# Expert FFN pipeline: the last chunk's transpose back, gating and scatter of each expert moved one step later, with the next expert's gather moved too

A Trainium2 kernel in raw Bass, reviewed for correctness before it was run.

## The reference

~~~python
import numpy as np
import jax
import jax.numpy as jnp
def _softmax(x, axis=-1):
    return jax.nn.softmax(x, axis=axis)
def _gelu(x):
    return jax.nn.gelu(x, approximate=True)
def _silu(x):
    return jax.nn.silu(x)
def _sigmoid(x):
    return jax.nn.sigmoid(x)
def _layernorm(x, axis=-1, eps=1e-05):
    m = jnp.mean(x, axis=axis, keepdims=True)
    v = jnp.var(x, axis=axis, keepdims=True)
    return (x - m) / jnp.sqrt(v + eps)
def _scatter_add(tgt, idx, src, axis=0):
    return tgt.at[idx].add(src)
def _segment_sum(src, seg, n):
    return jax.ops.segment_sum(src, seg, n)
kernel_name = 'mk_vit_tower_cls_d1_tok_img1024_r4_669928'
def setup_inputs(seed: int=0):
    np.random.seed(seed)
    _w = jnp.asarray
    def _rec_inputs():
        import jax
        import jax.numpy as jnp
        _rk = jax.random.key(seed)
        x = -0.000392918 + 0.999932 * jax.random.normal(jax.random.fold_in(_rk, 1), (32, 256, 256, 1), jnp.float32)
        cls_tok = 0.02 * jax.random.normal(jax.random.fold_in(_rk, 5), (1, 1, 256), jnp.float32)
        return (x, cls_tok)
    x, cls_tok = _rec_inputs()
    def _L0_tok_setup():
        import jax, jax.numpy as jnp
        import numpy as np
        INV_SQRT2 = 0.7071067811865476
        LEVEL = 3
        def _split(x, axis):
            ax = axis % x.ndim
            sl0 = [slice(None)] * x.ndim
            sl0[ax] = slice(0, None, 2)
            sl1 = [slice(None)] * x.ndim
            sl1[ax] = slice(1, None, 2)
            x0, x1 = (x[tuple(sl0)], x[tuple(sl1)])
            return ((x0 + x1) * INV_SQRT2, (x0 - x1) * INV_SQRT2)
        def _merge(lo, hi, axis):
            ax = axis % lo.ndim
            e = (lo + hi) * INV_SQRT2
            o = (lo - hi) * INV_SQRT2
            s = jnp.stack([e, o], axis=ax + 1)
            shape = list(lo.shape)
            shape[ax] *= 2
            return s.reshape(shape)
        def _dwt2(x):
            lo, hi = _split(x, -1)
            a, h = _split(lo, -2)
            v, d = _split(hi, -2)
            return (a, h, v, d)
        def _idwt2(a, h, v, d):
            lo = _merge(a, h, -2)
            hi = _merge(v, d, -2)
            return _merge(lo, hi, -1)
        key = jax.random.key(seed)
        ks = jax.random.split(key, 8)
        B, H, W = (16, 256, 256)
        x = jax.random.normal(ks[0], (B, H, W, 1), dtype=jnp.float32)
        na = H // 8 * (W // 8)
        n2 = H // 4 * (W // 4)
        n1 = H // 2 * (W // 2)
        scale = 0.02
        Wa = jax.random.normal(ks[1], (na, 1), dtype=jnp.float32) * scale
        ba = jnp.zeros((1,), jnp.float32)
        Wd1 = jax.random.normal(ks[2], (3 * na, 3), dtype=jnp.float32) * scale
        bd1 = jnp.zeros((3,), jnp.float32)
        Wd2 = jax.random.normal(ks[3], (3 * n2, 3), dtype=jnp.float32) * scale
        bd2 = jnp.zeros((3,), jnp.float32)
        Wd3 = jax.random.normal(ks[4], (3 * n1, 3), dtype=jnp.float32) * scale
        bd3 = jnp.zeros((3,), jnp.float32)
        return {'x': x, 'Wa': Wa, 'ba': ba, 'Wd1': Wd1, 'bd1': bd1, 'Wd2': Wd2, 'bd2': bd2, 'Wd3': Wd3, 'bd3': bd3}
    _L0_tok_all = _L0_tok_setup()
    _L0_tok_in = {k: v for k, v in _L0_tok_all.items() if k in ('Wa', 'ba', 'Wd1', 'bd1', 'Wd2', 'bd2', 'Wd3', 'bd3')}
    del _L0_tok_all
    def _L0_attn_setup():
        import jax, jax.numpy as jnp
        import numpy as np
        INF = 1000000000.0
        D = 256
        key = jax.random.key(seed)
        k_enc, k_r = jax.random.split(key)
        encoding = jax.random.normal(k_enc, (8, 512, D), dtype=jnp.float32)
        R = jax.random.normal(k_r, (D, D), dtype=jnp.float32) / D
        return {'encoding': encoding, 'R': R}
    _L0_attn_all = _L0_attn_setup()
    _L0_attn_in = {k: v for k, v in _L0_attn_all.items() if k in ('R',)}
    del _L0_attn_all
    def _L0_ffn_setup():
        import jax, jax.numpy as jnp
        import numpy as np
        EMBED_DIM = 256
        MLP_RATIO = 4
        NUM_EXPERTS = 8
        CAPACITY = 1.0
        LN_EPS = 1e-05
        def _layernorm(y, gamma, beta):
            mu = jnp.mean(y, axis=-1, keepdims=True)
            var = jnp.mean(jnp.square(y - mu), axis=-1, keepdims=True)
            return (y - mu) * jax.lax.rsqrt(var + LN_EPS) * gamma + beta
        key = jax.random.key(seed)
        k0, k1, k2, k3, k4, k5 = jax.random.split(key, 6)
        d = EMBED_DIM
        dd = EMBED_DIM * MLP_RATIO
        n = NUM_EXPERTS
        x = jax.random.normal(k0, (4, 512, d), dtype=jnp.float32)
        gate_w = jax.random.normal(k1, (n, d), dtype=jnp.float32) * 0.02
        ln_gamma = jnp.ones((d,), dtype=jnp.float32)
        ln_beta = jnp.zeros((d,), dtype=jnp.float32)
        fc1s = jax.random.normal(k2, (n, dd, d), dtype=jnp.float32) * (1.0 / np.sqrt(d))
        b1s = jax.random.normal(k3, (n, dd), dtype=jnp.float32) * 0.02
        fc2s = jax.random.normal(k4, (n, d, dd), dtype=jnp.float32) * (1.0 / np.sqrt(dd))
        b2s = jax.random.normal(k5, (n, d), dtype=jnp.float32) * 0.02
        return {'x': x, 'gate_w': gate_w, 'ln_gamma': ln_gamma, 'ln_beta': ln_beta, 'fc1s': fc1s, 'b1s': b1s, 'fc2s': fc2s, 'b2s': b2s}
    _L0_ffn_all = _L0_ffn_setup()
    _L0_ffn_in = {k: v for k, v in _L0_ffn_all.items() if k in ('gate_w', 'ln_gamma', 'ln_beta', 'fc1s', 'b1s', 'fc2s', 'b2s')}
    del _L0_ffn_all
    return {'x': x, 'cls_tok': cls_tok, 'L0_tok_Wa': _L0_tok_in['Wa'], 'L0_tok_ba': _L0_tok_in['ba'], 'L0_tok_Wd1': _L0_tok_in['Wd1'], 'L0_tok_bd1': _L0_tok_in['bd1'], 'L0_tok_Wd2': _L0_tok_in['Wd2'], 'L0_tok_bd2': _L0_tok_in['bd2'], 'L0_tok_Wd3': _L0_tok_in['Wd3'], 'L0_tok_bd3': _L0_tok_in['bd3'], 'L0_attn_R': _L0_attn_in['R'], 'L0_ffn_gate_w': _L0_ffn_in['gate_w'], 'L0_ffn_ln_gamma': _L0_ffn_in['ln_gamma'], 'L0_ffn_ln_beta': _L0_ffn_in['ln_beta'], 'L0_ffn_fc1s': _L0_ffn_in['fc1s'], 'L0_ffn_b1s': _L0_ffn_in['b1s'], 'L0_ffn_fc2s': _L0_ffn_in['fc2s'], 'L0_ffn_b2s': _L0_ffn_in['b2s']}
def reference(x, cls_tok, L0_tok_Wa, L0_tok_ba, L0_tok_Wd1, L0_tok_bd1, L0_tok_Wd2, L0_tok_bd2, L0_tok_Wd3, L0_tok_bd3, L0_attn_R, L0_ffn_gate_w, L0_ffn_ln_gamma, L0_ffn_ln_beta, L0_ffn_fc1s, L0_ffn_b1s, L0_ffn_fc2s, L0_ffn_b2s):
    import jax
    import jax.numpy as jnp
    def _L0_tok_ref(x, Wa, ba, Wd1, bd1, Wd2, bd2, Wd3, bd3):
        import jax, jax.numpy as jnp
        import numpy as np
        INV_SQRT2 = 0.7071067811865476
        LEVEL = 3
        def _split(x, axis):
            ax = axis % x.ndim
            sl0 = [slice(None)] * x.ndim
            sl0[ax] = slice(0, None, 2)
            sl1 = [slice(None)] * x.ndim
            sl1[ax] = slice(1, None, 2)
            x0, x1 = (x[tuple(sl0)], x[tuple(sl1)])
            return ((x0 + x1) * INV_SQRT2, (x0 - x1) * INV_SQRT2)
        def _merge(lo, hi, axis):
            ax = axis % lo.ndim
            e = (lo + hi) * INV_SQRT2
            o = (lo - hi) * INV_SQRT2
            s = jnp.stack([e, o], axis=ax + 1)
            shape = list(lo.shape)
            shape[ax] *= 2
            return s.reshape(shape)
        def _dwt2(x):
            lo, hi = _split(x, -1)
            a, h = _split(lo, -2)
            v, d = _split(hi, -2)
            return (a, h, v, d)
        def _idwt2(a, h, v, d):
            lo = _merge(a, h, -2)
            hi = _merge(v, d, -2)
            return _merge(lo, hi, -1)
        img = x[..., 0]
        B = img.shape[0]
        details = []
        cur = img
        for _ in range(LEVEL):
            cur, h, v, d = _dwt2(cur)
            details.append((h, v, d))
        aw = jax.nn.sigmoid(cur.reshape(B, -1) @ Wa + ba)
        rec = cur * aw[:, :, None]
        det_params = [(Wd1, bd1), (Wd2, bd2), (Wd3, bd3)]
        for (h, v, d), (Wd, bd) in zip(reversed(details), det_params):
            flat = jnp.stack([h, v, d], axis=1).reshape(B, -1)
            w = jax.nn.softmax(flat @ Wd + bd, axis=-1)
            rec = _idwt2(rec, h * w[:, 0, None, None], v * w[:, 1, None, None], d * w[:, 2, None, None])
        return rec
    def _L0_attn_ref(encoding, R):
        import jax, jax.numpy as jnp
        import numpy as np
        INF = 1000000000.0
        D = 256
        b, n, d = encoding.shape
        encR = jnp.einsum('bnd,de->bne', encoding, R)
        scores = jnp.einsum('bnd,bmd->bnm', encR, encoding)
        mask = jnp.where(jnp.tril(jnp.ones((n, n), dtype=bool)), 0.0, -INF).astype(scores.dtype)
        A = jax.nn.softmax(scores + mask, axis=2)
        return jnp.einsum('bnm,bmd->bnd', A, encoding)
    def _L0_ffn_ref(x, gate_w, ln_gamma, ln_beta, fc1s, b1s, fc2s, b2s):
        import jax, jax.numpy as jnp
        import numpy as np
        EMBED_DIM = 256
        MLP_RATIO = 4
        NUM_EXPERTS = 8
        CAPACITY = 1.0
        LN_EPS = 1e-05
        def _layernorm(y, gamma, beta):
            mu = jnp.mean(y, axis=-1, keepdims=True)
            var = jnp.mean(jnp.square(y - mu), axis=-1, keepdims=True)
            return (y - mu) * jax.lax.rsqrt(var + LN_EPS) * gamma + beta
        og_shape = x.shape
        d = og_shape[-1]
        xf = x.reshape(-1, d)
        bs = xf.shape[0]
        n = gate_w.shape[0]
        k = int(bs * CAPACITY) // n
        scores = xf @ gate_w.T
        scores = (jnp.tanh(scores) + 1.0) * 0.5
        vals, idx = jax.lax.top_k(scores.T, k)
        kept_w = vals.T
        flat_idx = idx.T.reshape(-1)
        y = xf[flat_idx].reshape(k, n, d)
        y = _layernorm(y, ln_gamma, ln_beta)
        h = jnp.einsum('knd,nfd->knf', y, fc1s) + b1s
        h = jax.nn.gelu(h, approximate=True)
        o = jnp.einsum('knf,ndf->knd', h, fc2s) + b2s
        o = o * kept_w[:, :, None]
        out = xf.at[flat_idx].add(o.reshape(k * n, d))
        return out.reshape(og_shape)
    h = _L0_tok_ref(x, L0_tok_Wa, L0_tok_ba, L0_tok_Wd1, L0_tok_bd1, L0_tok_Wd2, L0_tok_bd2, L0_tok_Wd3, L0_tok_bd3)
    h = jnp.concatenate([jnp.broadcast_to(cls_tok, (h.shape[0], 1, h.shape[2])), h], axis=1)
    h = h + _L0_attn_ref(_layernorm(h, axis=-1), L0_attn_R)
    h = h + _L0_ffn_ref(_layernorm(h, axis=-1), L0_ffn_gate_w, L0_ffn_ln_gamma, L0_ffn_ln_beta, L0_ffn_fc1s, L0_ffn_b1s, L0_ffn_fc2s, L0_ffn_b2s)
    return h
_drawn_inputs = setup_inputs
def setup_inputs(seed=0):
    import zlib
    import numpy as np
    out = dict(_drawn_inputs(seed))
    spreads = {'L0_tok_bd1': (0.0, 0.1),
     'L0_tok_bd2': (0.0, 0.1),
     'L0_tok_bd3': (0.0, 0.1),
     'L0_ffn_ln_gamma': (1.0, 0.2),
     'L0_ffn_ln_beta': (0.0, 0.1)}
    factors = {'L0_ffn_b1s': 8.0, 'L0_ffn_b2s': 6.067}
    for name, (base, spread) in spreads.items():
        noise = np.random.default_rng([zlib.crc32(name.encode()), seed]).standard_normal(out[name].shape)
        drawn = base * np.exp(spread * noise) if base else spread * noise
        out[name] = jnp.asarray(drawn.astype(out[name].dtype))
    for name, factor in factors.items():
        out[name] = (out[name] * factor).astype(out[name].dtype)
    return out
~~~

## The kernel before

This version passed the check below.

Parts that the change does not touch are left out, as marked.

~~~python
from contextlib import ExitStack
import concourse.bass as bass
from concourse import mybir
ALU = mybir.AluOpType
ACT = mybir.ActivationFunctionType
AX_X = mybir.AxisListType.X
F32 = mybir.dt.float32
F32R = mybir.dt.float32r
BF16 = mybir.dt.bfloat16
F16 = mybir.dt.float16
I32 = mybir.dt.int32
P = 128
NB = 32
NH = 2
D = 256
NT = 257
NE = 8
NF = 1024
KTOK = NB * NT // NE
NJ = 10
CG = 8
DG = D + NE
LEAF = 4
SLOTS = [P] * 8 + [KTOK - 8 * P]
CHUNKS = [(0, 3), (3, 6), (6, 9)]
TAIL_W = sum(SLOTS[6:])
EPS = 1e-5
MASKED = -1.0e9
PARTS = ((0, 0), (0, 1), (1, 0))
TESTS = 13
BITS = 26
CONST = {}
_at = 0
for _name, _n in [("ident", P), ("fwd", P), ("inv", P), ("same", P), ("before", P), ("causal", P),
                  ("sign", 3), ("slot", 9), ("batch", 1), ("diag", CG), ("pick", NJ), ("spread", 4 * P),
                  ("owner", 5), ("rep1", P), ("rep2", P), ("rep3", 2 * P)]:
    CONST[_name] = (_at, _at + _n)
    _at += _n
NCONST = _at
def build_program(nc, x, cls_tok, Wa, ba, Wd1, bd1, Wd2, bd2, Wd3, bd3, R, gate_w, gate_wT, gamma, beta,
                  fc1T, b1, fc2T, b2, b2T, const, out, debug=None):
    ctx = ExitStack()
    with ctx:
        def sb(name, shape, dt=F32):
            return ctx.enter_context(nc.sbuf_tensor(name, shape, dt))
        def sem(name):
            return ctx.enter_context(nc.semaphore(name))
        rows = nc.dram_tensor("rows", [NB * NT, DG], F32).ap()
        out_rows = out.rearrange("b t d -> (b t) d")
        bank = [ctx.enter_context(nc.psum_tensor(f"bank{i}", [P, 512], F32)) for i in range(8)]
# ... lines 51 to 53 left out
        RB = [{1: [bank[3 * h + k][:, 0:384] for k in range(3)], 3: [bank[3 * h + k][:, 384:480] for k in range(3)],
               2: [bank[6][:, 0:192], bank[6][:, 192:384], bank[7][:, 0:192]]} for h in range(NH)]
        RA = [bank[3 * h][:, 480:512] for h in range(NH)]
        C = sb("C", [P, NCONST])
        def cst(name):
            return C[:, CONST[name][0]:CONST[name][1]]
        ident = cst("ident")
        identb = sb("identb", [P, P], BF16)
        causalb = sb("causalb", [P, P], BF16)
# ... lines 63 to 70 left out
        GL = sb("GL", [P, NB, NH, NE])
        GM = sb("GM", [P, NB, NH, NE])
        sd0 = sb("sd0", [P, NB, NH])
        dm = sb("dm", [P, NB, NH])
        GV = sb("GV", [P, NH, 2, 4, NB])
        V = sb("V", [P, 2, NT])
# ... lines 77 to 95 left out
        TB = sb("TB", [P, 2, NT + 3], BF16)
# ... lines 97 to 99 left out
        SM = sb("SM", [P, 9, 3])
# ... lines 101 to 106 left out
        b2b = [sb(f"b2b{i}", [P, D]) for i in range(2)]
        ot = [sb(f"ot{i}", [P, D]) for i in range(2)]
        bn0 = sb("bn0", [P, NH, 6])
        bn1 = sb("bn1", [P, NH, 6])
# ... lines 111 to 115 left out
        def sb(name, shape, dt=F32):
            return phase.enter_context(nc.sbuf_tensor(name, shape, dt))
        BIG = sb("BIG", [P, NB * NH * D])
        XS = BIG[:, :].rearrange("p (h g b c) -> p h g b c", h=NH, b=NB, c=CG)
        ARENA = sb("ARENA", [P, 10816])
        a = [0]
        def cut(n):
            a[0] += n
            assert a[0] <= 10816, a[0]
            return ARENA[:, a[0] - n:a[0]]
        WP = cut(NH * D * NJ).rearrange("p (h c j) -> p h c j", h=NH, c=D)
        bsum = [{lv: cut((D >> lv) * 3) for lv in (1, 2, 3)} for _ in range(NH)]
# ... lines 128 to 136 left out
        Q = [cut(NH * D).rearrange("p (h c) -> p h c", h=NH) for _ in range(2)]
        Ex = [cut(NH * DG).rearrange("p (h c) -> p h c", h=NH) for _ in range(4)]
        ERT = [cut(2 * D).rearrange("p (c t) -> p c t", c=2) for _ in range(2)]
        PTS = [cut(384) for _ in range(2)]
        U = [cut(NH * DG).rearrange("p (h c) -> p h c", h=NH) for _ in range(2)]
# ... lines 142 to 147 left out
        ET = [sb(f"ET{i}", [P, 2, NT]) for i in range(2)]
# ... lines 149 to 151 left out
        ST = [sb(f"ST{i}", [P, 16]) for i in range(2)]
# ... lines 153 to 158 left out
        TUG = sb("TUG", [P, NB, NH, NE])
        TEG = sb("TEG", [P, NB, NH, NE])
        TST = sb("TST", [P, NB + 4, 16])
        LM = sb("LM", [CG * NJ, NB, CG])
# ... lines 163 to 168 left out
        CX = sb("CX", [P, DG])
# ... lines 170 to 176 left out
        WH = [[ctx.enter_context(nc.sbuf_tensor(f"w{l}{'hl'[i]}{eh}", [P, k, n], F32R)) for i in range(2)]
              for l, k, n in ((1, 2, NF), (2, 8, D)) for eh in range(2)]
        w1s, w2s = WH[0:2], WH[2:4]
        hT = [[ctx.enter_context(nc.sbuf_tensor(f"h{'hl'[i]}{p}", [P, 8, 384], F32R)) for i in range(2)]
              for p in range(2)]
        yT = [None, None]
        yT[0] = ctx.enter_context(nc.sbuf_tensor("yh", [P, 2, 384], F32R))
        raw = ctx.enter_context(nc.sbuf_tensor("raw", [P, 2 * NF], F32))
        yT[1] = ctx.enter_context(nc.sbuf_tensor("yl", [P, 2, 384], F32R))
        yr = ctx.enter_context(nc.sbuf_tensor("yr", [P, 2, 384], F32))
        oT = ctx.enter_context(nc.sbuf_tensor("oT", [P, 2, TAIL_W], F32))
        hr = [ctx.enter_context(nc.sbuf_tensor(f"hr{i}", [P, 384], F32)) for i in range(2)]
        ob = [ctx.enter_context(nc.sbuf_tensor(f"ob{i}", [P, D], F32)) for i in range(3)]
        yg = [ctx.enter_context(nc.sbuf_tensor(f"yg{i}", [P, 9, DG], F32)) for i in range(2)]
        names = """ld_const ld_x0 ld_x1 ld_x2 ld_x3 ld_par ld_band0 ld_band1 ld_band2 ld_band3 ld_bias ld_cls cvt wp wp_part wp_v rep lg_mm lg_m lg_r z_mm z_c z_e bw_t bw_c w8_mm w8
# ... lines 192 to 194 left out
            gt_c gt_t gt_v vt_st vsp_t vsp thr tc cn tk_c tk_mm
            ohd smm smc ixc ixd wld bld0 bld1 whi wlo hhi hlo yhi yr gat00 gat01 gat02 gat10 gat11 gat12 yt_t yt hmm hact om oadd omul omt oev obk scat0 scat1 scat2 idc""".split()
        s = {n: sem(n) for n in names}
        def after(eng, name, count):
            if not isinstance(count, int) or count > 0:
                eng.wait_ge(s[name], count)
        def apart(eng):
            eng.nop(nofuse=True)
        LAG = 4
        UNROLL = 4
# ... lines 205 to 208 left out
        HEAD, TAIL = 4, 28
        def steps(eng, emit):
            def images(i, k, bounded):
                return [Step(i, k)] + [Step(i, k + d) if not bounded or 0 <= k + d < NB else None
                                       for d in range(1, -LAG - 1, -1)]
            for k in range(HEAD):
                emit(*images(0, k, True))
            with eng.Fori(HEAD // UNROLL, TAIL // UNROLL) as i:
                for k in range(UNROLL):
                    emit(*images(i, k, False))
            for k in range(TAIL, NB + LAG):
                emit(*images(0, k, True))
        class Job:
            def __init__(self, el, k):
                self.el, self.eh, self.c = el + k // 6, k // 3 % 2, k % 3
                self.q, self.j, self.p = self.el * 2 + self.eh, el * 6 + k, k % 2
                self.e = self.el + 4 * self.eh
                self.q_next = not (isinstance(self.q, int) and self.q == NE - 1)
                self.t0, self.t1 = CHUNKS[self.c]
                self.w = sum(SLOTS[self.t0:self.t1])
        def early(prev, tiles):
            return tiles[:max(0, len(tiles) - 3)] if prev else tiles
        def spread(tiles, at, steps_):
            return [tile for i, tile in enumerate(tiles) if (i + 1) * steps_ // (len(tiles) + 1) == at]
        def back_bank(t):
            return bank[4 + t % 2][:, 0:D] if t < 8 else bank[4][:, D:2 * D]
        def jobs(eng, emit):
            def one(el, k):
                if isinstance(el, int) and el == 0 and k < 3:
                    tiles = [[(3, t) for t in range(9)], [(6, t) for t in range(5)], [(6, t) for t in range(5, 9)]][k]
                else:
                    far = k // 3 * 3 + 6
                    tiles = [(far, t) for t in range(*((0, 2), (2, 5), (5, 9))[k % 3])]
                last = isinstance(el, int) and el == 3
                emit(Job(el, k - 1) if k or not isinstance(el, int) or el else None, Job(el, k),
                     Job(el, k + 1) if not last or k < 5 else None,
                     [(Job(el, f), t) for f, t in tiles if not last])
            for k in range(6):
                one(0, k)
            with eng.Fori(1, 3) as el:
                for k in range(6):
                    one(el, k)
            for k in range(6):
                one(3, k)
            emit(Job(3, 5), None, None, [])
        block = ctx.enter_context(nc.Block())
        @block.sync
        def _(sp):
# ... lines 257 to 284 left out
            def emit(_t, _nxt, _a, _b, _c, _d, m):
                if m:
                    dst = out_img[bass.ds(m.n, 1), D:].rearrange("b (h p d) -> p (b h) d", h=NH, p=P)
                    sp.wait_ge(s["base"], m.n + 1)
                    sp.dma_start(dst, Bs[m.p][:, :, :]).then_inc(s[f"base_st{m.p}"], 16)
                    dst = rows_img[bass.ds(m.n, 1), DG:].rearrange("b (h p d) -> p (b h) d", h=NH, p=P)[:, :, 0:D]
                    sp.wait_ge(s["yp"], m.n + 1)
                    sp.dma_start(dst, Yp[m.p][:, :, :]).then_inc(s[f"yp_st{m.p}"], 16)
            steps(sp, emit)
            def weights(el, eh, layer):
                q, e = el * 2 + eh, el + 4 * eh
                after(sp, "wlo", q * 2 + layer)
                if layer == 0:
                    sp.dma_start(raw[:, :], fc1T[bass.ds(e, 1), :, :].rearrange("e p c -> p (e c)"))\
                        .then_inc(s["wld"], 16)
                else:
                    sp.dma_start(raw[:, :], fc2T[bass.ds(e, 1), :, :].rearrange("e p c -> p (e c)"))\
                        .then_inc(s["wld"], 16)
                    after(sp, "oadd", (q - 1) * 6)
                    sp.dma_start(b2b[eh][:, :], b2[bass.ds(e, 1), :].partition_broadcast(P).rearrange("p e d -> p (e d)"))\
                        .then_inc(s[f"bld{eh}"], 16)
            sp.wait_ge(s["cls_g"], 1)
# ... lines 307 to 313 left out
            weights(0, 1, 1)
            with sp.Fori(1, 4) as el:
                for eh in range(2):
                    for layer in range(2):
                        weights(el, eh, layer)
            for r in range(3):
                sp.wait_ge(s[f"scat{r}"], 16 * 3 * NE)
        @block.gpsimd
        def _(po):
# ... lines 323 to 331 left out
            def columns(m):
                after(po, "xc", m.n)
                after(po, "z_done", m.n - 1)
                xv = XS[:, :, :, bass.ds(m.n, 1), :].rearrange("p h g b c -> p h g (b c)")
                x0, x1 = xv[:, :, :, 0::2], xv[:, :, :, 1::2]
                dst = Xc[m.p]
# ... lines 338 to 344 left out
                g.tensor_tensor(dst[:, :, 32:64], L2[:, :, 0::2], L2[:, :, 1::2], ALU.subtract).then_inc(s["xc"], 1)
            def emit(t, nxt, _a, b, _c, _d, m):
                if b:
                    after(po, "hcE", b.n - 1)
                po.wait_ge(s["var"], t.n + 1)
                g.tensor_tensor(ST[t.p][:, 8:14], A6[:, :], mhalf[:, :], ALU.pow).then_inc(s["pow"], 1)
                if nxt:
                    columns(nxt)
                po.wait_ge(s["pow"], t.n + 1)
                g.tensor_copy(TST[:, bass.ds(t.n, 1), :].rearrange("p b k -> p (b k)"), ST[t.p][:, :])\
                    .then_inc(s["tab"], 1)
            for q in range(4):
# ... lines 357 to 365 left out
            low(0, 0, 1)
            tok = bass.IndirectOffsetOnAxis
            def gather(job):
                eh = job.eh
                for t, m in enumerate(SLOTS):
                    po.wait_ge(s["ixd"], job.q * 9 + t + 1)
                    apart(po)
                    g.indirect_dma_start(out=yg[eh][0:m, t, :], out_offset=None, in_=rows,
                                         in_offset=tok(ap=idx[eh][0:m, t:t + 1], axis=0))\
                        .then_inc(s[f"gat{eh}{t // 3}"], 16)
                if not isinstance(job.q, int) or job.q > 1:
                    for r in range(3):
                        po.wait_ge(s[f"scat{r}"], (job.q - 1) * 48)
                apart(po)
                g.tensor_copy(sidx[eh][:, 0:8], idx[eh][:, 0:8])
                g.tensor_copy(sidx[eh][0:SLOTS[8], 8:9], idx[eh][0:SLOTS[8], 8:9]).then_inc(s["idc"], 1)
            def scatter(job):
                for t in range(job.t0, job.t1):
                    m = SLOTS[t]
                    po.wait_ge(s["omul"], job.q * 9 + t + 1)
                    if t == 0:
                        po.wait_ge(s["idc"], job.q + 1)
                        for r in range(3):
                            after(po, f"scat{r}", job.q * 48)
                    apart(po)
                    g.indirect_dma_start(out=out_rows, out_offset=tok(ap=sidx[job.eh][0:m, t:t + 1], axis=0),
                                         in_=ob[t % 3][0:m, :], in_offset=None, compute_op=ALU.add)\
                        .then_inc(s[f"scat{t % 3}"], 16)
            po.wait_ge(s["cls_st"], 48)
            for q in range(2):
                po.wait_ge(s[f"base_st{q}"], 16 * NB // 2)
                po.wait_ge(s[f"yp_st{q}"], 16 * NB // 2)
            po.wait_ge(s["vt_st"], 32)
            gather(Job(0, 0))
            def emit(prev, cur, nxt, _tiles):
                if prev:
                    scatter(prev)
                if nxt and cur.q_next and cur.c != 1:
                    low(1 - cur.eh, cur.q + 1, cur.c // 2)
                if cur and cur.c == 0 and cur.q_next:
                    gather(Job(cur.el, cur.eh * 3 + 3))
            jobs(po, emit)
        @block.scalar
        def _(act):
            act.dma_start(bandb[:, 0:1], ba.unsqueeze(0).partition_broadcast(NB).rearrange("p a b -> p (a b)"))\
                .then_inc(s["ld_bias"], 16)
            for q, b in ((1, bd1), (4, bd2), (7, bd3)):
                act.dma_start(bandb[:, q:q + 3], b.unsqueeze(0).partition_broadcast(NB)
                              .rearrange("p a b -> p (a b)")).then_inc(s["ld_bias"], 16)
            A = nc.scalar
            for h in range(NH):
                for n, levels in enumerate(((1, 3), (2,))):
                    act.wait_ge(s["rep"], 2 * h + n + 1)
                    for lv in levels:
                        last = A.activation(bsum[h][lv], RB[h][lv][1], ACT.Copy)
                    last.then_inc(s["wp_v"], 1)
            act.wait_ge(s["cls_d"], 3)
            A.activation(cgl[:, :], cgl[:, :], ACT.Tanh).then_inc(s["cls_a"], 1)
            act.wait_ge(s["z_c"], 3)
            A.activation(z2[:, 1:NJ], z2[:, 1:NJ], ACT.Exp)
            A.activation(z2[:, 0:1], zz[:, 0:1], ACT.Exp, scale=-1.0).then_inc(s["z_e"], 1)
            def emit(t, _nxt, _a, b, c, d, m):
                if d:
# ... lines 429 to 436 left out
                if c:
                    after(act, "sm", c.n - 1)
                    act.wait_ge(s["et"], c.n + 1)
                    A.activation(ET[c.p][:, :, 1:NT], Tb[:, :].rearrange("p (c t) -> p c t", c=2), ACT.Copy)\
                        .then_inc(s["et_ev"], 1)
                if d:
                    after(act, "av", d.n - 1)
                    act.wait_ge(s["pt"], d.n + 1)
                    A.activation(PTS[d.p][:, :], Pb[:, 0:384], ACT.Copy).then_inc(s["pt_ev"], 1)
                if b:
                    after(act, "h1", b.n - 3)
                    act.wait_ge(s["st0_b"], b.n + 1)
                    A.activation(hc[b.r][:, :, :], Hb[:, :].rearrange("p (h c) -> p h c", h=NH), ACT.Copy)
                if c:
                    act.wait_ge(s["er"], c.n + 1)
                    A.activation(ERT[c.p][:, :, :], Rb[:, :].rearrange("p (c t) -> p c t", c=2), ACT.Copy)\
                        .then_inc(s["er_ev"], 1)
                if b:
                    after(act, "av", b.n - 3)
                    act.wait_ge(s["nrm"], t.n + 1)
                    for h in range(NH):
                        last = A.activation(Ex[b.r][:, h, 0:D], Hb[:, h * D:(h + 1) * D], ACT.Identity,
                                            bias=N6[t.p][:, h:h + 1], scale=ST[t.p][:, 8 + h:9 + h])
                    last.then_inc(s["hcE"], 1)
                if m:
                    after(act, f"yp_st{m.p}", m.h * 16)
                    act.wait_ge(s["nrm"], t.n + 1)
                    for h in range(NH):
                        last = A.activation(Yp[m.p][:, h, :], H1[m.p][:, h, :], ACT.Identity,
                                            bias=N6[t.p][:, 4 + h:5 + h], scale=ST[t.p][:, 12 + h:13 + h])
                    last.then_inc(s["yp"], 1)
                    after(act, f"base_st{m.p}", m.h * 16)
                    for h in range(NH):
                        last = A.activation(Bs[m.p][:, h, :], H1[m.p][:, h, :], ACT.Identity,
                                            bias=N6[t.p][:, 2 + h:3 + h], scale=O1[t.p][:, h:h + 1])
                    last.then_inc(s["base"], 1)
            steps(act, emit)
            def high(eh, q, layer):
                hi = (w1s, w2s)[layer][eh][0]
                act.wait_ge(s["wld"], (q * 2 + layer + 1) * 16)
                A.activation(hi[:, :, :].rearrange("p a b -> p (a b)"), raw[:, :], ACT.Copy).then_inc(s["whi"], 1)
            def high_rows(job):
                act.wait_ge(s["yr"], job.j + 1)
                after(act, "hmm", job.j * 8)
                A.activation(yT[0][:, :, 0:job.w], yr[:, :, 0:job.w], ACT.Copy).then_inc(s["yhi"], 1)
            act.wait_ge(s["gt_c"], 6)
            A.activation(GM[:, :, :, :], GL[:, :, :, :], ACT.Tanh).then_inc(s["gt_t"], 1)
            def emit(prev, cur, nxt, _tiles):
                if cur:
                    for f in range(8):
                        n = cur.j * 8 + f + 1
                        after(act, "hlo", n - 2)
                        act.wait_ge(s["hmm"], n)
                        apart(act)
                        A.activation(hr[f % 2][:, 0:cur.w], Lb[f % 3][:, 0:cur.w], ACT.Gelu_apprx_tanh,
                                     bias=b1s[:, bass.ds(cur.e, 1), f]).then_inc(s["hact"], 1)
                        act.wait_ge(s["hact"], n)
                        A.activation(hT[cur.p][0][:, f, 0:cur.w], hr[f % 2][:, 0:cur.w], ACT.Copy)\
                            .then_inc(s["hhi"], 1)
                if nxt:
                    high_rows(nxt)
                if cur and cur.q_next and cur.c != 1:
                    high(1 - cur.eh, cur.q + 1, cur.c // 2)
                if prev:
                    for t in range(prev.t0, prev.t1):
                        m = SLOTS[t]
                        if prev.c < 2:
                            act.wait_ge(s["oadd"], prev.q * 6 + t + 1)
                            src = ot[t % 2][0:m, :]
                        else:
                            act.wait_ge(s["obk"], prev.q + 1)
                            src = back_bank(t)[0:m, :]
                        after(act, f"scat{t % 3}", (prev.q * 3 + t // 3) * 16)
                        apart(act)
                        A.activation(ob[t % 3][0:m, :], src, ACT.Copy,
                                     scale=yg[prev.eh][0:m, t, bass.ds(prev.e + D, 1)]).then_inc(s["omul"], 1)
            act.wait_ge(s["xc"], NB)
            high(0, 0, 0)
            high(0, 0, 1)
            act.wait_ge(s["ld_par"], 96)
            high_rows(Job(0, 0))
            jobs(act, emit)
        @block.tensor
        def _(pe):
            T = nc.tensor
            pe.wait_ge(s["ld_const"], 16)
            def repeat(lv, h, out_, k):
                r = D >> lv + 1
                if lv == 3:
                    w, src = cst("rep3")[0:32, h * P:(h + 1) * P], slice(0, 32)
                else:
                    w, src = cst(f"rep{lv}")[h * r:(h + 1) * r, :], slice(h * r, (h + 1) * r)
                return T.matmul(out_, w, (bandA[src, :] if k is None else band[lv][src, k, :]), start=True, stop=True)
            for h in range(NH):
                for lv in (1, 3):
                    if h == 0:
                        pe.wait_ge(s[f"ld_band{lv}"], 16)
# ... lines 534 to 538 left out
                if h == 0:
                    pe.wait_ge(s["ld_band2"], 16)
                else:
                    pe.wait_ge(s["wp"], 1)
                for k in range(3):
# ... lines 544 to 546 left out
            for h in range(NH):
                pe.wait_ge(s["wp"], h + 1)
                for c in range(ng):
                    if c % (ng // 2) == 0:
                        pe.wait_ge(s[f"ld_x{2 * h + c // (ng // 2)}"], 16)
                    last = T.matmul(Zb[0:CG * NJ, 0:NB * CG], WP[:, h, c * CG:(c + 1) * CG, :].rearrange("p c j -> p (c j)"),
                                    XS[:, h, c, :, :].rearrange("p b c -> p (b c)"),
                                    start=(h == 0 and c == 0), stop=(h == NH - 1 and c == ng - 1))
            last.then_inc(s["lg_mm"], 1)
            pe.wait_ge(s["cls_t"], 1)
            for c in range(2):
                last = T.transpose(Tb[:, c * P:(c + 1) * P], CX[:, c * P:(c + 1) * P], ident)
            last.then_inc(s["et0"], 1)
            pe.wait_ge(s["lg_r"], 1)
            T.matmul(Hb[0:NB, 0:NJ], lgr[:, :], cst("pick")[0:CG * NJ, :], start=True, stop=True).then_inc(s["z_mm"], 1)
            pe.wait_ge(s["bw_t"], 1)
            T.transpose(Hb[0:NJ, 32:32 + NB], bw[:, :], ident[0:NB, 0:NB]).then_inc(s["z_mm"], 1)
            pe.wait_ge(s["bw_c"], 1)
            for q in range(LEAF):
# ... lines 566 to 571 left out
            def emit(_t, _nxt, a, b, c, d, _m):
# ... lines 573 to 577 left out
                if c:
                    after(pe, "et_ev", c.n)
                    pe.wait_ge(s["hcE"], c.n + 1)
                    for j in range(2):
                        for h in range(NH):
                            last = T.transpose(Tb[:, j * D + h * P:j * D + (h + 1) * P],
                                               Ex[c.r][:, h, j * P:(j + 1) * P], ident)
                    last.then_inc(s["et"], 1)
                if a:
# ... lines 587 to 590 left out
                if d:
# ... lines 592 to 594 left out
                    for q, c0 in enumerate((1, 130, 258)):
                        last = T.transpose(Pb[:, q * P:(q + 1) * P], Pr[d.p][:, c0:c0 + P], ident)
                    last.then_inc(s["pt"], 1)
                if c:
# ... lines 599 to 629 left out
            for h in range(NH):
                for eh in range(2):
                    q = 2 * h + eh
                    last = T.transpose(bank[0][:, q * P:(q + 1) * P],
                                       GV[:, h, eh, :, :].rearrange("p e b -> p (e b)"), ident)
            last.then_inc(s["vsp"], 1)
            with pe.Fori(0, BITS // TESTS) as i:
# ... lines 637 to 639 left out
            pe.wait_ge(s["tk_c"], 1)
            T.matmul(bank[2][:, 0:2], cst("same"), cgt[:, :], start=True, stop=True)
            T.matmul(bank[3][:, 0:2], cst("before"), tot[:, :], start=True, stop=True).then_inc(s["tk_mm"], 1)
            pe.wait_ge(s["tk_c"], 2)
            T.matmul(bank[4][:, 0:2], cst("before"), tot[:, :], start=True, stop=True).then_inc(s["tk_mm"], 1)
            def place(job, t):
                n, m = job.q * 9 + t, SLOTS[t]
                if t == 0:
                    pe.wait_ge(s["ohd"], job.q + 1)
                after(pe, "smc", n)
                T.matmul(bank[7][0:m, 0:NT + 3], oh[:, t * P:t * P + m], TB[:, job.eh, :], start=True,
                         stop=True).then_inc(s["smm"], 1)
            def turn(job):
                after(pe, "yt", job.j)
                pe.wait_ge(s[f"gat{job.eh}{job.c}"], 48 * (job.el + 1))
                for d in range(2):
                    for t in range(job.t0, job.t1):
                        m, at = SLOTS[t], (t - job.t0) * P
                        last = T.transpose(bank[2 + d][:, at:at + m], yg[job.eh][0:m, t, d * P:(d + 1) * P],
                                           ident[0:m, 0:m])
                last.then_inc(s["yt_t"], 1)
            def emit(prev, cur, nxt, tiles):
                if cur:
                    if cur.c == 0:
                        pe.wait_ge(s["wlo"], cur.q * 2 + 1)
                    pe.wait_ge(s["yt"], cur.j + 1)
                    for f in range(8):
                        after(pe, "hact", cur.j * 8 + max(0, f - 2))
                        for n, (d, i, k) in enumerate((d, i, k) for d in range(2) for i, k in PARTS):
                            last = T.matmul(Lb[f % 3][:, 0:cur.w], w1s[cur.eh][i][:, d, f * P:(f + 1) * P],
                                            yT[k][:, d, 0:cur.w], start=(n == 0), stop=(n == 5))
                        last.then_inc(s["hmm"], 1)
                        for tile in spread(early(prev, tiles), f, 8):
                            place(*tile)
                if nxt:
                    turn(nxt)
                if prev:
                    if prev.c == 0:
                        pe.wait_ge(s["wlo"], prev.q * 2 + 2)
                    pe.wait_ge(s["hlo"], (prev.j + 1) * 8)
                    for t in range(prev.t0, prev.t1) if prev.c < 2 else ():
                        at = (t - prev.t0) * P
                        after(pe, "oadd", prev.q * 6 + t - 1)
                        if t < 2:
                            after(pe, "omul", prev.q * 9)
                        for n, (f, i, k) in enumerate((f, i, k) for f in range(8) for i, k in PARTS):
                            last = T.matmul(bank[4 + t % 2][:, 0:D], hT[prev.p][i][:, f, at:at + P],
                                            w2s[prev.eh][k][:, f, :], start=(n == 0), stop=(n == 23))
                        last.then_inc(s["om"], 1)
                        for tile in spread(tiles[-3:], t - prev.t0, 3):
                            place(*tile)
                    if prev.c == 2:
                        for d in range(2):
                            after(pe, "oadd", prev.q * 6 + 5 + d)
                            for n, (f, i, k) in enumerate((f, i, k) for f in range(8) for i, k in PARTS):
                                last = T.matmul(bank[4 + d][:, 0:TAIL_W], w2s[prev.eh][i][:, f, d * P:(d + 1) * P],
                                                hT[prev.p][k][:, f, 0:TAIL_W], start=(n == 0), stop=(n == 23))
                            last.then_inc(s["omt"], 1)
                            for tile in spread(tiles, d, 2):
                                place(*tile)
                        pe.wait_ge(s["oev"], prev.q * 2 + 2)
                        for d in range(2):
                            for t in range(prev.t0, prev.t1):
                                m, at = SLOTS[t], (t - prev.t0) * P
                                last = T.transpose(back_bank(t)[0:m, d * P:(d + 1) * P], oT[:, d, at:at + m], ident)
                        last.then_inc(s["obk"], 1)
            pe.wait_ge(s["tc"], 1)
            for t in range(9):
                place(Job(0, 0), t)
                if t == 5:
                    turn(Job(0, 0))
            jobs(pe, emit)
        @block.vector
        def _(dve):
            v = nc.vector
            dve.wait_ge(s["ld_const"], 16)
            v.tensor_copy(identb[:, :], ident)
            v.tensor_copy(sameh[:, :], cst("same"))
            v.tensor_copy(causalb[:, :], cst("causal")).then_inc(s["cvt"], 1)
            parts = [0]
            def weights_as_image(lv, h):
                B, sign = RB[h][lv], cst("sign")[:, lv - 1:lv]
                bs = bsum[h][lv]
                v.scalar_tensor_tensor(out=bs, in0=B[2], scalar=sign, in1=bs, op0=ALU.mult, op1=ALU.add)\
                    .then_inc(s["wp_part"], 1)
                parts[0] += 1
                dve.wait_ge(s["wp_part"], parts[0])
                j0 = 1 + 3 * (3 - lv)
                dst = WP[:, h, :, j0:j0 + 3].rearrange("p (x s u) j -> p x s u j", x=D >> lv, s=2)
                for q, op in ((0, ALU.add), (1, ALU.subtract)):
                    for u in range(1 << (lv - 1)):
                        last = v.scalar_tensor_tensor(out=dst[:, :, q, u, :], in0=B[0].rearrange("p (x j) -> p x j", j=3),
                                                      scalar=sign, in1=bs.rearrange("p (x j) -> p x j", j=3),
                                                      op0=ALU.mult, op1=op)
                return last
            for h in range(NH):
                dve.wait_ge(s["wp_v"], 2 * h + 1)
# ... lines 737 to 756 left out
            for e in range(NE):
                last = v.tensor_tensor_reduce(out=junk[:, :], in0=CX[:, 0:D], in1=gwb[:, e, :], scale=1.0, scalar=0.0,
                                              op0=ALU.mult, op1=ALU.add, accum_out=CX[:, D + e:D + e + 1])
                last = link(last)
# ... lines 761 to 763 left out
            for e in range(NE):
                link(v.tensor_tensor_reduce(out=junk[:, :], in0=ch[:, 0:D], in1=gwb[:, e, :], scale=1.0, scalar=0.0,
                                            op0=ALU.mult, op1=ALU.add, accum_out=ch[:, D + e:D + e + 1]))
            link(v.bn_aggr(cst8[:, 4:6], cbn[:, :]))
# ... lines 768 to 823 left out
            def emit(t, _nxt, a, b, c, d, m):
# ... lines 825 to 831 left out
                if d:
                    dve.wait_ge(s["eg_ev"], d.n + 1)
                    v.tensor_copy(TEG[:, bass.ds(d.n, 1), :, :].rearrange("p b h e -> p (b h) e"), Ex[d.r][:, :, D:DG])\
                        .then_inc(s["teg"], 1)
                if b:
                    dve.wait_ge(s["st0_b"], b.n + 1)
                    apart(dve)
                    for h in range(NH):
                        last = v.bn_aggr(st[:, 2 * h:2 + 2 * h], bn0[:, h, :])
# ... lines 841 to 853 left out
                if a:
                    dve.wait_ge(s["z_done"], a.n + 1)
                    for g0, g1 in ((0, 2), (2, 8)):
                        w = W8[:, bass.ds(a.n, 1), g0:g1].to_broadcast([P, NH, g1 - g0]).unsqueeze(3)\
                            .to_broadcast([P, NH, g1 - g0, 32])
                        v.tensor_tensor(Zw.rearrange("p h (g c) -> p h g c", g=8)[:, :, g0:g1, :],
# ... lines 860 to 1023 left out
            def place(job, t):
                m, n = SLOTS[t], job.q * 9 + t
                if t == 0:
                    if not isinstance(job.q, int) or job.q > 1:
                        for c in range(3):
                            dve.wait_ge(s[f"gat{job.eh}{c}"], 48 * job.el)
                        dve.wait_ge(s["idc"], job.q - 1)
                r0 = n * 3
                B = bank[7]
# ... lines 1033 to 1053 left out
            def low_rows(job):
                dve.wait_ge(s["yhi"], job.j + 1)
                v.tensor_tensor(yT[1][:, :, 0:job.w], yr[:, :, 0:job.w], yT[0][:, :, 0:job.w], ALU.subtract)\
                    .then_inc(s["yt"], 1)
            def emit(prev, cur, nxt, tiles):
                if cur:
                    for f in range(8):
                        n = cur.j * 8 + f + 1
                        dve.wait_ge(s["hhi"], n)
                        v.tensor_tensor(hT[cur.p][1][:, f, 0:cur.w], hr[f % 2][:, 0:cur.w],
                                        hT[cur.p][0][:, f, 0:cur.w], ALU.subtract).then_inc(s["hlo"], 1)
                        for tile in spread(early(prev, tiles), f, 8):
                            place(*tile)
# ... lines 1067 to 1070 left out
                if prev:
                    if prev.c == 0:
                        dve.wait_ge(s[f"bld{prev.eh}"], (prev.el + 1) * 16)
                    for t in range(prev.t0, prev.t1) if prev.c < 2 else ():
                        m = SLOTS[t]
# ... lines 1076 to 1078 left out
                        else:
                            dve.wait_ge(s["omul"], prev.q * 9 + t - 1)
                        v.tensor_tensor(ot[t % 2][0:m, :], bank[4 + t % 2][0:m, 0:D], b2b[prev.eh][0:m, :], ALU.add)\
                            .then_inc(s["oadd"], 1)
                        for tile in spread(tiles[-3:], t - prev.t0, 3):
                            place(*tile)
                        if nxt and t == prev.t0:
                            low_rows(nxt)
                    if prev.c == 2:
                        for d in range(2):
# ... lines 1089 to 1092 left out
                            v.tensor_scalar(oT[:, d, :], bank[4 + d][:, 0:TAIL_W], b2c[:, bass.ds(prev.e, 1), d], None,
                                            ALU.add).then_inc(s["oev"], 1)
                            if nxt and d == 1:
                                low_rows(nxt)
# ... lines 1097 to 1163 left out
def kernel(x, cls_tok, L0_tok_Wa, L0_tok_ba, L0_tok_Wd1, L0_tok_bd1, L0_tok_Wd2, L0_tok_bd2, L0_tok_Wd3, L0_tok_bd3,
# ... lines 1165 to 1191 left out
    args = [nc.dram_tensor(f"in_{k}", a.shape, mybir.dt.from_np(a.dtype), kind="ExternalInput").ap()
            for k, a in arrays.items()]
    out = nc.dram_tensor("out_0", (NB, NT, D), F32, kind="ExternalOutput").ap()
# ... lines 1195 to 1198 left out
~~~

## The change

The change takes the tail of each expert (transposing `oT` back, scaling by the gate, scatter-adding three row tiles) off the step that starts the next expert. A helper `behind(cur)` names the previous expert's chunk 2. Its tail is now run inside the next expert's chunk 1 step: on TensorE after hidden block 0, on ScalarE after hidden block 2, and on GpSimd after the other scatter of that step. This gives the `oT` evacuation the time of the next step's hidden block 0 to finish before TensorE needs it. The gather for the following expert moves from chunk 0 to chunk 1, so that it still comes after the scatter that frees its buffers.

~~~diff
--- before.py
+++ after.py
@@ -231,8 +231,11 @@
         def spread(tiles, at, steps_):
             return [tile for i, tile in enumerate(tiles) if (i + 1) * steps_ // (len(tiles) + 1) == at]
         def back_bank(t):
             return bank[4 + t % 2][:, 0:D] if t < 8 else bank[4][:, D:2 * D]
+        def behind(cur):
+            if cur and cur.c == 1 and not (isinstance(cur.q, int) and cur.q == 0):
+                return Job(cur.el, cur.eh * 3 - 1)
         def jobs(eng, emit):
             def one(el, k):
                 if isinstance(el, int) and el == 0 and k < 3:
                     tiles = [[(3, t) for t in range(9)], [(6, t) for t in range(5)], [(6, t) for t in range(5, 9)]][k]
@@ -397,13 +400,15 @@
                 po.wait_ge(s[f"yp_st{q}"], 16 * NB // 2)
             po.wait_ge(s["vt_st"], 32)
             gather(Job(0, 0))
             def emit(prev, cur, nxt, _tiles):
-                if prev:
+                if prev and (prev.c < 2 or not cur):
                     scatter(prev)
-                if nxt and cur.q_next and cur.c != 1:
+                if cur and cur.q_next and cur.c != 1:
                     low(1 - cur.eh, cur.q + 1, cur.c // 2)
-                if cur and cur.c == 0 and cur.q_next:
+                if behind(cur):
+                    scatter(behind(cur))
+                if cur and cur.c == 1 and cur.q_next:
                     gather(Job(cur.el, cur.eh * 3 + 3))
             jobs(po, emit)
         @block.scalar
         def _(act):
@@ -480,8 +485,21 @@
                 after(act, "hmm", job.j * 8)
                 A.activation(yT[0][:, :, 0:job.w], yr[:, :, 0:job.w], ACT.Copy).then_inc(s["yhi"], 1)
             act.wait_ge(s["gt_c"], 6)
             A.activation(GM[:, :, :, :], GL[:, :, :, :], ACT.Tanh).then_inc(s["gt_t"], 1)
+            def gated(job):
+                for t in range(job.t0, job.t1):
+                    m = SLOTS[t]
+                    if job.c < 2:
+                        act.wait_ge(s["oadd"], job.q * 6 + t + 1)
+                        src = ot[t % 2][0:m, :]
+                    else:
+                        act.wait_ge(s["obk"], job.q + 1)
+                        src = back_bank(t)[0:m, :]
+                    after(act, f"scat{t % 3}", (job.q * 3 + t // 3) * 16)
+                    apart(act)
+                    A.activation(ob[t % 3][0:m, :], src, ACT.Copy,
+                                 scale=yg[job.eh][0:m, t, bass.ds(job.e + D, 1)]).then_inc(s["omul"], 1)
             def emit(prev, cur, nxt, _tiles):
                 if cur:
                     for f in range(8):
                         n = cur.j * 8 + f + 1
@@ -492,25 +510,16 @@
                                      bias=b1s[:, bass.ds(cur.e, 1), f]).then_inc(s["hact"], 1)
                         act.wait_ge(s["hact"], n)
                         A.activation(hT[cur.p][0][:, f, 0:cur.w], hr[f % 2][:, 0:cur.w], ACT.Copy)\
                             .then_inc(s["hhi"], 1)
+                        if f == 2 and behind(cur):
+                            gated(behind(cur))
                 if nxt:
                     high_rows(nxt)
                 if cur and cur.q_next and cur.c != 1:
                     high(1 - cur.eh, cur.q + 1, cur.c // 2)
-                if prev:
-                    for t in range(prev.t0, prev.t1):
-                        m = SLOTS[t]
-                        if prev.c < 2:
-                            act.wait_ge(s["oadd"], prev.q * 6 + t + 1)
-                            src = ot[t % 2][0:m, :]
-                        else:
-                            act.wait_ge(s["obk"], prev.q + 1)
-                            src = back_bank(t)[0:m, :]
-                        after(act, f"scat{t % 3}", (prev.q * 3 + t // 3) * 16)
-                        apart(act)
-                        A.activation(ob[t % 3][0:m, :], src, ACT.Copy,
-                                     scale=yg[prev.eh][0:m, t, bass.ds(prev.e + D, 1)]).then_inc(s["omul"], 1)
+                if prev and (prev.c < 2 or not cur):
+                    gated(prev)
             act.wait_ge(s["xc"], NB)
             high(0, 0, 0)
             high(0, 0, 1)
             act.wait_ge(s["ld_par"], 96)
@@ -657,8 +666,15 @@
                         m, at = SLOTS[t], (t - job.t0) * P
                         last = T.transpose(bank[2 + d][:, at:at + m], yg[job.eh][0:m, t, d * P:(d + 1) * P],
                                            ident[0:m, 0:m])
                 last.then_inc(s["yt_t"], 1)
+            def back(job):
+                pe.wait_ge(s["oev"], job.q * 2 + 2)
+                for d in range(2):
+                    for t in range(job.t0, job.t1):
+                        m, at = SLOTS[t], (t - job.t0) * P
+                        last = T.transpose(back_bank(t)[0:m, d * P:(d + 1) * P], oT[:, d, at:at + m], ident)
+                last.then_inc(s["obk"], 1)
             def emit(prev, cur, nxt, tiles):
                 if cur:
                     if cur.c == 0:
                         pe.wait_ge(s["wlo"], cur.q * 2 + 1)
@@ -668,8 +684,10 @@
                         for n, (d, i, k) in enumerate((d, i, k) for d in range(2) for i, k in PARTS):
                             last = T.matmul(Lb[f % 3][:, 0:cur.w], w1s[cur.eh][i][:, d, f * P:(f + 1) * P],
                                             yT[k][:, d, 0:cur.w], start=(n == 0), stop=(n == 5))
                         last.then_inc(s["hmm"], 1)
+                        if f == 0 and behind(cur):
+                            back(behind(cur))
                         for tile in spread(early(prev, tiles), f, 8):
                             place(*tile)
                 if nxt:
                     turn(nxt)
@@ -696,14 +714,10 @@
                                                 hT[prev.p][k][:, f, 0:TAIL_W], start=(n == 0), stop=(n == 23))
                             last.then_inc(s["omt"], 1)
                             for tile in spread(tiles, d, 2):
                                 place(*tile)
-                        pe.wait_ge(s["oev"], prev.q * 2 + 2)
-                        for d in range(2):
-                            for t in range(prev.t0, prev.t1):
-                                m, at = SLOTS[t], (t - prev.t0) * P
-                                last = T.transpose(back_bank(t)[0:m, d * P:(d + 1) * P], oT[:, d, at:at + m], ident)
-                        last.then_inc(s["obk"], 1)
+                        if not cur:
+                            back(prev)
             pe.wait_ge(s["tc"], 1)
             for t in range(9):
                 place(Job(0, 0), t)
                 if t == 5:
~~~

## The check

The check is the build for the chip, then a run in the instruction-level simulator with its race detector on. The run must end, and the outputs must be finite and agree with the reference within bounds. The ways it can end:

A. it passes
B. a data race: two accesses to the same memory (SBUF, PSUM or DRAM) that nothing orders, a PSUM bank conflict among them
C. a semaphore race: a wait that different increments can meet, or an increment or clear that is not ordered with a wait and can change what the wait sees
D. deadlock or hang: instructions wait on each other for ever, whether the build finds the cycle, the simulator stops, or the run times out
E. NaN or inf turns up in an output or on the way
F. wrong values: finite, but they differ from the reference by more than the check allows
G. a read of memory that was never written or still holds another tile's data, or an access out of bounds
H. the build refuses the kernel: no space, an operand or instruction that the hardware rules do not allow, or a check of the builder such as low-precision accumulation
I. the chip stops the program with an error

## The review, before the run

**Helper indices.** For `eh = 1`, `Job(el, 2)` is q = 2·el, c = 2, p = 0. For `eh = 0`, `Job(el, -1)` gives el-1, eh = 1, c = 2, p = 1, j = 6·el-1. Both name the previous expert's last chunk. The int/symbolic split matches the existing `Job(el, k - 1)` use. The last expert is drained through `not cur` on all three changed engines.

**TensorE, banks 4 and 5.** `omt` is still issued in step (q+1, 0). `back` runs one step later behind `pe.wait_ge(s["oev"], job.q * 2 + 2)`, so VectorE has finished reading both banks. The next overwrite, chunk 0 of q+1, has `after(pe, "omul", prev.q * 9)`, which covers ScalarE's reads of tiles 6 to 8. Safe.

**`oT`.** It is next written only after a later `omt`, which follows `back` on TensorE. Safe.

**ScalarE.** In step (q+1, 1), `gated(behind(cur))` comes after f = 2 and `gated(prev)` at the end. `omul` therefore still counts tiles 6, 7, 8 of q before tile 0 of q+1. The tail's `scat` wait is (3q+2)·16, which chunks 0 and 1 supply. Safe in itself.

**`yg` and the gather.** The gather for q+2 follows `scatter(behind(cur))` in GpSimd order, and that scatter waits for the `omul` of the last reader. The gather for q = 1 at cur = (0, 1) is the first use of `yg[1]`. Safe.

**Weights.** Changing `nxt` to `cur` in the condition for `low` alters nothing, because `q_next` is false for the last job.

**GpSimd scatter order: the place that deserves the least trust.** In a chunk 1 step, `emit` first runs `scatter(prev)`, with prev = (q+1, 0). Only after that does it run `scatter(behind(cur))`, which is (q, 2). But `scatter` at t = 0 contains `after(po, f"scat{r}", job.q * 48)` for every r. That asks for all nine scatters of the earlier expert.

Numbers for the first occurrence, cur = `Job(0, 4)` (q = 1, c = 1):

- prev = `Job(0, 3)` (q = 1, c = 0), and `behind(cur)` = `Job(0, 2)` (q = 0, c = 2).
- Scatters issued so far are (0, 0) and (0, 1), two on each `scat` semaphore, so each stands at 32.
- `scatter(prev)` at t = 0 waits for `omul` ≥ 10, then `idc` ≥ 2, then `scat0..2` ≥ 48.
- The missing 16 on each come from tiles 6, 7 and 8 of q = 0, which the same engine issues after this call.

The `scat` wait alone cannot be met, since GpSimd cannot pass it to reach the scatter that feeds it.

ScalarE closes a second cycle even earlier:

- `gated(behind)` raises `omul` to 9. `gated(prev)` at t = 0 then waits for `scat0` ≥ (1·3+0)·16 = 48.
- GpSimd's `omul` ≥ 10 needs exactly that activation, so GpSimd waits on ScalarE and ScalarE waits on a scatter that GpSimd has not issued.

In the old code `scatter(prev)` for (0, 2) ran in step (1, 0), before the scatter of (1, 0), so 48 was reached. No other engine increments `scat`. The Trainium skill's PSUM page states that the GpSimd and ScalarE queues are strict FIFO, so nothing can overtake.

**What could fail earlier.** Up to this point the new order adds no unordered access. The first `back` and `gated` calls are guarded by `oev`, `obk` and `scat`. No shape, dtype, numerics or allocation changes. The stop falls in the second expert, before any output check.

Chances: A 2%, B 2%, C 1%, D 93%, E 0%, F 1%, G 0%, H 1%, I 0%.

Forecast: D

## The result

The version deadlocked.

~~~text
DeadlockException: Deadlock detected!
simulate(): machine quiescent with 45 timeline(s) still parked — deadlock:
  core 0 I-1994: parked on SemWait { wait: SyncWait { sync_type: semaphore, id: 215, ant_name: Some("scat0"), wait_mode: sem_ge_imm, wait_value: Some(48), wait_reg: None }, receive_overhead_ns: 4 }
  core 0 I-4695: parked on DeviceAcquire { device: Engine { engine: PE, component: WAIT_STAGE }, role: OTHER, parts: DeviceParts { mask: 65535, mode: 0 } }
  core 0 I-4695: parked on SemWait { wait: SyncWait { sync_type: semaphore, id: 208, ant_name: Some("hact"), wait_mode: sem_ge_imm, wait_value: Some(41), wait_reg: None }, receive_overhead_ns: 29 }
  core 0 I-4696: parked on DeviceAcquire { device: Engine { engine: PE, component: WAIT_STAGE }, role: OTHER, parts: DeviceParts { mask: 65535, mode: 0 } }
  core 0 I-4697: parked on DeviceAcquire { device: Engine { engine: PE, component: WAIT_STAGE }, role: OTHER, parts: DeviceParts { mask: 65535, mode: 0 } }
  core 0 I-4698: parked on DeviceAcquire { device: Engine { engine: PE, component: WAIT_STAGE }, role: OTHER, parts: DeviceParts { mask: 65535, mode: 0 } }
  core 0 I-4699: parked on DeviceAcquire { device: Engine { engine: PE, component: WAIT_STAGE }, role: OTHER, parts: DeviceParts { mask: 65535, mode: 0 } }
  core 0 I-4700: parked on DeviceAcquire { device: Engine { engine: PE, component: WAIT_STAGE }, role: OTHER, parts: DeviceParts { mask: 65535, mode: 0 } }
  core 0 I-4702: parked on DeviceAcquire { device: Engine { engine: PE, component: WAIT_STAGE }, role: OTHER, parts: DeviceParts { mask: 65535, mode: 0 } }
  core 0 I-4703: parked on DeviceAcquire { device: Engine { engine: PE, component: WAIT_STAGE }, role: OTHER, parts: DeviceParts { mask: 65535, mode: 0 } }
  core 0 I-4713: parked on DeviceAcquire { device: Engine { engine: PE, component: WAIT_STAGE }, role: OTHER, parts: DeviceParts { mask: 65535, mode: 0
~~~

## The repair

A later version passed the same check. Against the failing version:

~~~diff
--- before.py
+++ after.py
@@ -395,24 +395,24 @@
                                          in_=ob[t % 3][0:m, :], in_offset=None, compute_op=ALU.add)\
                         .then_inc(s[f"scat{t % 3}"], 16)
             po.wait_ge(s["cls_st"], 48)
             for q in range(2):
                 po.wait_ge(s[f"base_st{q}"], 16 * NB // 2)
                 po.wait_ge(s[f"yp_st{q}"], 16 * NB // 2)
             po.wait_ge(s["vt_st"], 32)
             gather(Job(0, 0))
             def emit(prev, cur, nxt, _tiles):
+                if behind(cur):
+                    scatter(behind(cur))
                 if prev and (prev.c < 2 or not cur):
                     scatter(prev)
                 if cur and cur.q_next and cur.c != 1:
                     low(1 - cur.eh, cur.q + 1, cur.c // 2)
-                if behind(cur):
-                    scatter(behind(cur))
                 if cur and cur.c == 1 and cur.q_next:
                     gather(Job(cur.el, cur.eh * 3 + 3))
             jobs(po, emit)
         @block.scalar
         def _(act):
             act.dma_start(bandb[:, 0:1], ba.unsqueeze(0).partition_broadcast(NB).rearrange("p a b -> p (a b)"))\
                 .then_inc(s["ld_bias"], 16)
             for q, b in ((1, bd1), (4, bd2), (7, bd3)):
                 act.dma_start(bandb[:, q:q + 3], b.unsqueeze(0).partition_broadcast(NB)
~~~

## Which parts matter

Each of these was run through the same check:

- only the part of the repair at lines 404 to 404 (from `if prev and (prev.c < 2 or not cur):`) of the failing version: failed with a data race ("RaceCondition: Single-core race (core 0) / WRITE(sidx0) without proper synchronization with prior op READ(sidx0) that updates scat0 to 80, but this WRITE only waited on scat0 >= 48. / Prior Instruction I-759 :  PL DMACopy out=[dt.float32@out_0_set:[[256, 8224], [1, 256]]] in=[dt.float32@ob0_set:[[256, 128], [1, 256]], dt.int32@sidx0_set+6:[[9, 128], [1, 1]], R[Pool_last_index_757]] queue=qPoolDynamic mode=Copy oob_is_err=True cce_op=AluOpType.add single_packet=False ant_dge_precooked=False  update:S[scat0]+=16")
- only the part of the repair at lines 408 to 409 (from `if behind(cur):`) of the failing version: deadlocked, as before

## Why

**The fault.** The change moved the chunk 2 tail of every expert but the last into the next expert's chunk 1 step. ScalarE put the moved work before the new chunk's tiles, and GpSimd put it after them. In ScalarE's `emit`, `gated(behind(cur))` runs after hidden block `f == 2`, and `gated(prev)` runs at the end. In GpSimd's `emit`, `scatter(prev)` runs first and `scatter(behind(cur))` after it; the `low` call between them does not run in a chunk 1 step.

**The arithmetic.** The first step where `behind(cur)` names a job is cur = `Job(0, 4)` (q = 1, c = 1). There prev is `Job(0, 3)` (q = 1, c = 0) and `behind(cur)` is `Job(0, 2)` (q = 0, c = 2). GpSimd has issued tiles 0 to 5 of expert 0, two per semaphore, so `scat0`, `scat1` and `scat2` stand at 32.

1. ScalarE, `f == 2`: `gated(behind(cur))` handles tiles 6 to 8. Each waits for `scat` ≥ (0·3+2)·16 = 32, which is met. `omul` reaches 9.
2. ScalarE finishes `f` = 3 to 7. `hact` reaches 40.
3. ScalarE, end of step: `gated(prev)` at t = 0 waits for `scat0` ≥ (1·3+0)·16 = 48.
4. GpSimd, start of step: `scatter(prev)` at t = 0 waits for `omul` ≥ 1·9+0+1 = 10. Its own `scat` ≥ 48 waits come next.
5. GpSimd, later in the step: `scatter(behind(cur))` would issue tiles 6 to 8 and raise each `scat` to 48.

Step 3 needs step 5. Step 5 stands behind step 4 on GpSimd, and step 4 needs the `omul` that ScalarE raises only after step 3. The `scat` waits behind step 4 would block GpSimd by themselves too, since GpSimd would issue the missing scatters only later.

**The message.** The printed wait on `scat0` for 48 fits step 3. The list does not name its engine, but GpSimd reaches its own `scat0` wait only after `omul` ≥ 10. TensorE's wait for `hact` 41 fits `cur.j * 8 + max(0, f - 2)` with j = 5, f = 3. That is the step after `Job(0, 4)`, and `hact` has stopped at 40.

**The repair.** It is a move, and both halves are needed. `scatter(behind(cur))` now comes before `scatter(prev)`. It needs only `omul` ≥ 7, 8 and 9, which ScalarE supplies at `f == 2` without any newer scatter. The `scat` semaphores reach 48, ScalarE's step 3 passes, `omul` reaches 10, and `scatter(prev)` proceeds. This restores the order of tiles that both engines' counts assume, so it cures the cycle.

The two part runs confirm this:

- **Deletion alone:** tiles 6 to 8 are not scattered, `scat` stays at 32, and the kernel deadlocked as before.
- **Insertion alone:** the call stands in both places. `scat0` goes to 48 with tile 6 of expert 0 and to 64 with tile 0 of q = 1. The second scatter of tile 6 takes it to 80. The gather for q = 2 then rewrites `sidx[0]` after waiting for only (2-1)·48 = 48. The tool reports exactly that: a read at `sidx0_set+6` that updates `scat0` to 80, against a write that waited for 48. By the code the cycle at this step is gone, but the duplicate breaks the counting.

The rest of the change, namely `back`, `gated`, the `low` condition and the later gather, is left untouched by the repair.

**Not settled.** The parked list is cut off, so GpSimd's entry is not visible. Some VectorE and GpSimd lines are left out.

## On a chip

A chip would very likely hang too (not run): the Trainium skill's PSUM page gives ScalarE and GpSimd strict FIFO queues, so nothing can overtake the blocked waits. Its page on debugging hangs lists an unsatisfiable set of semaphore waits among the causes of a hang. The cycle itself rests on the code.

## The review in hindsight

The review was right. The deciding step was writing out one real step, cur = `Job(0, 4)`, with its prev and `behind(cur)`. It counted the scatters issued by then, 32 on each `scat`, against the 48 that `scatter(prev)` and `gated(prev)` demand.

It also compared the two engines' orders. ScalarE handles the old tail before the new chunk, while GpSimd takes them the other way round. It found both ways of blocking and called the one through ScalarE the earlier, which is the one that the tool's `scat0` and `hact` values fit.

One small reservation: "No other engine increments `scat`" was stated without limit although parts of the engine programs are left out. The printed lines show only `scatter` doing so, and the runs are consistent with that.

## What to carry to other kernels

When deferred work is moved into a later step, write down for every engine the order of the old and the new item in that step. Counted semaphores such as `omul` and `scat` assume one order of tiles, so producer and consumer engines must keep the same one. Take the first step where the deferred item appears and put numbers on each wait before and after it. Move such a call in one edit: left in both places, it raises its semaphore twice, and later waits on that semaphore can be met too early.
